# A change to a kernel

A Trainium2 kernel in raw Bass. Each change is traced through the code before it is run; then its result is given, and at the end why.

## The inputs

From the reference program:

~~~python
kernel_name = 'mk_decoder_postln_d2_seqx_r4_a55b09'
~~~

The reference program's inputs, by name, type and shape:

~~~text
x: float32 [4, 1024, 256]
ctx_1024: float32 [4, 77, 256]
L0_attn_rel_pos: float32 [1]
L0_attn_Wq: float32 [256, 256]
L0_attn_Wk: float32 [256, 256]
L0_attn_Wv: float32 [256, 256]
L0_attn_Wo: float32 [256, 256]
L0_xattn_W_out: float32 [256, 256]
L0_xattn_b_out: float32 [256]
L0_ffn_router_w: float32 [256, 64]
L0_ffn_router_b: float32 [64]
L0_ffn_w1: float32 [64, 256, 64]
L0_ffn_b1: float32 [64, 64]
L0_ffn_w2: float32 [64, 64, 256]
L0_ffn_b2: float32 [64, 256]
L0_ffn_sw1: float32 [2, 256, 512]
L0_ffn_sb1: float32 [2, 512]
L0_ffn_sw2: float32 [2, 512, 256]
L0_ffn_sb2: float32 [2, 256]
L1_attn_w_q: float32 [64, 256]
L1_attn_w_k: float32 [64, 256]
L1_attn_w_v: float32 [64, 256]
L1_attn_w_o: float32 [256, 64]
L1_attn_gate: float32 [1]
L1_attn_memory: float32 [64, 64]
L1_attn_memory_norm: float32 [64]
L1_xattn_W_q: float32 [256, 256]
L1_xattn_W_k: float32 [256, 256]
L1_xattn_W_v: float32 [256, 256]
L1_xattn_W_o: float32 [256, 256]
L1_xattn_b_o: float32 [256]
L1_ffn_router_w: float32 [8, 256]
L1_ffn_w_gate: float32 [8, 512, 256]
L1_ffn_w_up: float32 [8, 512, 256]
L1_ffn_w_down: float32 [8, 256, 512]
~~~

## The kernel

This version passes the check below. Parts that the changes do not touch are left out, as marked.

~~~python
from contextlib import ExitStack
import numpy as np
import concourse.bass as bass
from concourse import mybir
F32 = mybir.dt.float32
ALU = mybir.AluOpType
ACT = mybir.ActivationFunctionType
AX = mybir.AxisListType
P = 128
NB, SEQ, DM = 4, 1024, 256
NT = NB * SEQ
KC = DM // P
# ... lines 13 to 16 left out
RH, RD = 8, 32
MEM = 64
STEPS = SEQ // P
# ... lines 20 to 23 left out
K0 = 8
R0 = P
QUADS0 = -(-(NT * K0 // R0 + E0 - 1) // 4)
ROWS0 = 4 * QUADS0 * R0
CLEAR = 16
UNITS = ES * HS // P
# ... lines 30 to 35 left out
class Banks:
    def __init__(self, jobs, rings, uses):
        self.place, turn = {}, {r: 0 for r in rings}
        for job, ring in jobs:
            k = rings[ring][turn[ring] % len(rings[ring])]
            turn[ring] += 1
            self.place[job] = (k, uses.get(k, 0))
            uses[k] = uses.get(k, 0) + 1
def take(nc, sems, name):
    sems.append(nc.alloc_semaphore(name))
# ... lines 46 to 56 left out
class SharedExperts:
    def __init__(self, nc, ctx, sems):
        def sb(name, shape):
            return ctx.enter_context(nc.sbuf_tensor(f"shared_{name}", shape, F32))
        self.wide = ctx.enter_context(nc.psum_tensor("wide", [P, 4, 512], F32))
# ... lines 62 to 67 left out
    def load_rows(self, sp, src_t, s):
        for b in range(NB):
            at = b * SEQ + s * P
            sp.dma_start(self.sx[:, s % 2, :, b * P:(b + 1) * P],
                         src_t[:, at:at + P].rearrange("(c p) n -> p c n", p=P)).then_inc(self.sx_in[s % 2], 16)
# ... lines 73 to 103 left out
        self.eng, self.link = eng, link
    def __call__(self, ins):
        self.link.n += 1
        ins.then_inc(self.link.sem, 1)
        self.eng.wait_ge(self.link.sem, self.link.n)
class Rest:
    def __init__(self, nc, ctx, link):
        self.nc, self.link, self.begun = nc, link, False
        self.ones = ctx.enter_context(nc.sbuf_tensor("rest_ones", [P, 2, NB], F32))
    def __call__(self, pool):
        step = Step(pool, self.link)
        if not self.begun:
            self.begun = True
# ... lines 117 to 123 stand in the diff
        for stage, ahead, part in sequence:
# ... lines 125 to 137 stand in the diff
        out.append(job)
        for _ in range(behind.get(job, 0)):
            out.append(("unit", unit, 0))
            unit += 1
    assert unit == UNITS
    return out
def with_late(order):
    behind = [("x0t", 0, 1), ("sig", 0, 0), ("tri", 0, 1), ("num", 0, 1), ("ct", 0, 0), ("wo", 0, 1)]
    for i in range(4):
        behind += [("q", i, 1), ("mx", i, 1), ("mx", i, 3), ("num", i + 1, 1)]
    out = []
    for job in order:
        out.append(job)
        if job in behind:
            out.append(("late", STEPS * K0 + 1 - len(behind) + behind.index(job), 0))
    return out
# ... lines 154 to 169 stand in the diff
    ("ln2", 3, 0), ("put", 4, 0), ("lqk", 1, 0), ("mx", 2, 0), ("lv", 1, 0), ("sig", 1, 0), ("x2t", 3, 0),
    ("mx", 2, 1), ("x2t", 3, 1), ("kvt", 1, 0), ("rt", 3, 0), ("mx", 2, 2), ("tri", 1, 0), ("tri", 1, 1),
    ("mx", 2, 3), ("num", 1, 0), ("num", 1, 1), ("top", 3, 0), ("mt", 2, 0), ("up", 1, 0),
    ("sc", 2, 0), ("ct", 1, 0), ("x0t", 0, 0), ("x0t", 0, 1),
    ("sc", 2, 1), ("wo", 1, 0), ("wo", 1, 1), ("pv", 2, 0),
    ("sc", 2, 2), ("ln1", 1, 0), ("pv", 2, 1), ("sc", 2, 3), ("pv", 2, 2), ("pv", 2, 3),
]
def attention_phase(nc, sems, shared, layer, d, src, src_t, dst, dst_t, experts, prefetch, lists, slots, weights, page_ends,
# ... lines 178 to 184 stand in the diff
    E = experts
    R, K = (R0, K0) if first else (R1, K1)
    TS = NB * P
    with ExitStack() as ctx:
        def sb(name, shape, dt=F32):
            return ctx.enter_context(nc.sbuf_tensor(f"{name}_{layer}", shape, dt))
        def sem(name):
            return take(nc, sems, f"{name}_{layer}")
        wide = units.wide
        psum = {k: ctx.enter_context(nc.psum_tensor(f"bank{k}_{layer}", [P, 512], F32)) for k in range(4)}
        psum["w"] = wide
        ident = sb("ident", [P, P])
        head_mask = sb("head_mask", [P, P // XD])
# ... lines 198 to 204 left out
        wout = sb("wout", [P, KC, DM])
# ... lines 206 to 213 left out
        x1t = sb("x1t", [P, KC, TS])
        z2 = [sb("z2", [P, NB, DM])]
# ... lines 216 to 227 left out
        x2t = sb("x2t", [P, KC, TS])
# ... lines 229 to 233 left out
        before = sb("before", [P, P])
# ... lines 235 to 240 left out
        late = sb("late", [P, NB, E])
        chosen = sb("chosen", [P, NB, E])
        counts = sb("counts", [P, NB + 1, E])
        place = sb("place", [P, NB, E])
        slot = sb("slot", [P, NB, K])
        if first:
# ... lines 247 to 249 left out
            wo = sb("wo", [P, KC, DM])
# ... lines 251 to 255 left out
            b2 = sb("b2", [E, DM])
            sb2 = sb("sb2", [P, 2, DM])
            qk = units.sw1[:].rearrange("p c (a n) -> p (c a) n", a=2)
            v, kr = (units.sx[:, k].rearrange("p c (b n) -> p (c b) n", b=2) for k in range(2))
            prob = spare[:, 0:4096].rearrange("p (h n) -> p h n", h=2)
            z2 = [spare[:, n:n + 1024].rearrange("p (b n) -> p b n", b=NB) for n in (7168, 6144)] + z2
            zero = sb("zero", [P, DM])
# ... lines 263 to 266 left out
            x2s = sb("x2s", [P, NB, DM])
            rest = sb("rest", [P, NB, E])
            cw = sb("cw", [P, NB, E])
            cwt = sb("cwt", [E, TS])
            qt = x1t
        else:
            xt, qt = (units.sw2[:].rearrange("p (k c n) m -> p k c (n m)", k=2, c=KC)[:, k] for k in range(2))
            wlin = sb("wlin", [P, KC, 3, MEM])
            wo = sb("wo", [P, DM])
# ... lines 276 to 285 left out
            sig = sb("sig", [P, 2, 2, P])
# ... lines 287 to 295 left out
            x2 = units.sw1[:].rearrange("p k (b n) -> p k b n", b=NB)
# ... lines 297 to 300 left out
        full, free = shared.full, shared.free
# ... lines 302 to 305 left out
        xt_in = [sem(f"xt_in{k}") for k in range(2)] if first else None
# ... lines 307 to 309 left out
        x1b_done = sem("x1b_done")
        x2_done = sem("x2_done")
# ... lines 312 to 314 left out
        sent_rows = [sem(f"sent_rows{k}") for k in range(1 if first else 2)]
        mask_done = sem("mask_done")
        slot_done = sem("slot_done")
        scattered = [sem(f"scattered{k}") for k in range(3 if first else 2)]
        if first:
            cw_done = sem("cw_done")
            sent_cols = sem("sent_cols")
            sent_place, sent_cw = sem("sent_place"), sem("sent_cw")
            blank = [sem(f"blank{i}") for i in range(STEPS)]
# ... lines 324 to 327 left out
        def filled(eng, job):
            k, use = plan.place[job]
            eng.wait_ge(full[k], use + 1)
            return psum[k]
        def emptied(eng, job):
            k, use = plan.place[job]
            eng.wait_ge(free[k], use + 1)
        def empties(ins, job):
            ins.then_inc(free[plan.place[job][0]], 1)
        def col(t):
            return t.rearrange("(c p) n -> p c n", p=P)
        def blanks(i):
            most = [(NB * P * K0 * (n + 1) // R0 + E - 1) // CLEAR + 1 for n in range(STEPS)]
            return range(most[i - 1] if i else 0, most[i])
        def clearing(n):
            if n < 3:
                return [(0, at) for at in blanks(0)[n * 2:(n + 1) * 2]]
            return [(n - 2, at) for at in blanks(n - 2)] if n - 2 < STEPS else []
        loads = [(ident[:], d["ident"]), (head_mask[:], d["head_mask"]), (causal[:], d["causal"]),
                 (wout[:], col(d["wout"])), (bout[:], d["bout"]), (router[:], col(d["router"])),
                 (before[:], d["before"]), (ones_sq[:], d["ones_sq"]),
                 (ctx_t, d["ctx_t"].rearrange("b (c p) n -> p b c n", p=P))]
        if first:
            loads += [(wqk[:, :, 0:DM], col(d["wq"])), (wqk[:, :, DM:], col(d["wk"])), (wv[:], col(d["wv"])),
                      (wo[:], col(d["wo"])), (scale_qk[:, 0:2], d["decay_q"]), (decay_s[:], d["decay_s"]),
                      (block_mask[:], d["block_mask"]),
                      (router_b[:], d["router_b"].broadcast_to([P, E])), (b2[:], d["b2"]),
                      (sb2[:], d["sb2"]),
                      (ctx_rows, d["ctx"].rearrange("b k n -> k b n"))]
        else:
# ... lines 358 to 360 left out
            for h in range(2):
                rows_h = slice(h * MEM, (h + 1) * MEM)
                loads += [(wo[rows_h], d["wo1"]), (memory[rows_h, 0:MEM], d["memory"]),
# ... lines 364 to 370 left out
        def _(sp):
            def load(i):
                span = slice(i * P, (i + 1) * P)
                if kept:
                    of_rows, count = kept[i]
                    sp.wait_ge(of_rows, count)
                sp.dma_start(x[:, i % 2], src[:, span, :].rearrange("b s n -> s b n")).then_inc(x_in[i % 2], 16)
            def load_t(i):
                span = slice(i * P, (i + 1) * P)
                if first:
                    for b in range(NB):
                        sp.dma_start(xt[:, i % 2, :, b * P:(b + 1) * P],
                                     src_t[b, :, span].rearrange("(c p) n -> p c n", p=P)).then_inc(xt_in[i % 2], 16)
            begin_here(sp)
            load(0)
            load_t(0)
            for dst_ap, src_ap in loads:
                sp.dma_start(dst_ap, src_ap).then_inc(consts, 16)
            load(1)
            load_t(1)
            prefetch(sp, 0)
# ... lines 392 to 452 stand in the diff
                sp.wait_ge(sent_cols, 64 * STEPS)
                sp.wait_ge(sent_place, 16 * STEPS)
                sp.wait_ge(sent_cw, 16 * STEPS)
        @block.gpsimd
        def _(pool):
            step = Step(pool, shared.pool_step)
            def norm_scale(which, i):
                var, mean = mv[:, which, :, 1], mv[:, which, :, 0]
                pool.wait_ge(mv_done[which], 2 * (i + 1))
                step(nc.gpsimd.tensor_tensor(rs[:, which, 0], var, eps[:], ALU.add))
                nc.gpsimd.tensor_tensor(rs[:, which, 2], mean, minus[:], ALU.mult)
                step(nc.gpsimd.tensor_tensor(rs[:, which, 1], rs[:, which, 0], half[:], ALU.pow))
                nc.gpsimd.tensor_tensor(rs[:, which, 3], rs[:, which, 2], rs[:, which, 1], ALU.mult)\
# ... lines 466 to 471 left out
            if first:
                nc.gpsimd.memset(zero[:], 0.0).then_inc(pool_ready, 1)
            pool.wait_ge(pool_ready, POOL_READY - (2 if first else 0))
            if not first:
                for n in range(LATE, LATE + 3):
                    late_on_pool(pool, n)
            pool.wait_ge(consts, 16 * len(loads))
            if first:
                for n in range(ES):
                    nc.gpsimd.tensor_tensor(b2[:], b2[:], sb2[0:E, n], ALU.add).then_inc(pool_ready, 1)
                    pool.wait_ge(pool_ready, POOL_READY - 1 + n)
            for stage, i, part_no in order:
                if stage == "late":
# ... lines 485 to 490 stand in the diff
                    nc.gpsimd.tensor_tensor(x1b[:, i % ahead], x[:, i % 2], bout[:].unsqueeze(1).broadcast_to([P, NB, DM]), ALU.add)\
                        .then_inc(x1b_done, 1)
# ... lines 493 to 510 stand in the diff
                        if b == 2:
                            pool.wait_ge(scattered[i % 2], 16 * (NB * K1 * (i // 2) + b * K1))
                        for k in range(K1):
                            pool.indirect_dma_start(
                                out=lists, out_offset=bass.IndirectOffsetOnAxis(ap=slots[:, b, i, k:k + 1], axis=0),
                                in_=x2[:, i % 2, b, :], in_offset=None).then_inc(scattered[i % 2], 16)
            if first:
                pool.wait_ge(blank[STEPS - 1], 16 * len(blanks(STEPS - 1)))
        @block.scalar
        def _(act):
            def move(out, in_, job):
                empties(nc.scalar.activation(out, in_, ACT.Copy), job)
# ... lines 523 to 526 left out
            for job in order:
                stage, i, p = job
                pair = slice(2 * p, 2 * p + 2)
                if stage == "unit":
                    units.activate(nc, act, i, wide[:, 0])
                if stage in ("v", "kt"):
                    ps = filled(act, job)
                    move((v if stage == "v" else kr)[:, pair], ps[:].rearrange("p (b n) -> p b n", b=2), job)
                if stage == "mix":
                    ps = filled(act, job)
                    move(ot[:, :, p * 2 * P:(p + 1) * 2 * P], ps[:].rearrange("p (c n) -> p c n", c=KC), job)
                if stage in ("x0t", "x1t", "x2t"):
                    out = {"x0t": xt, "x1t": x1t, "x2t": x2t}[stage]
                    ps = filled(act, job)
                    if stage == "x2t" and first and i:
                        act.wait_ge(sent_cols, 64 * i)
                    move(out[:, :, p * 2 * P:(p + 1) * 2 * P].rearrange("p c (b n) -> p b c n", b=2),
                         ps[:].rearrange("p (b c n) -> p b c n", b=2, c=KC), job)
                if stage == "lqk":
                    if i:
                        act.wait_ge(sig_done, i)
                    ps = filled(act, job)
                    nc.scalar.activation(grow[:, 0], ps[:], ACT.Exp)
                    empties(nc.scalar.activation(grow[:, 1], ps[:], ACT.Relu), job)
                if stage == "lv":
                    move(vt[:], filled(act, job)[:, 0:2 * P], job)
                if stage == "kvt":
                    ps = filled(act, job)
                    nc.scalar.activation(sigk[:], ps[:, 0:NB * MEM].rearrange("p (b n) -> p b n", b=NB), ACT.Copy)
                    move(v[:, :, 0:MEM], ps[:, NB * MEM:].rearrange("p (b n) -> p b n", b=NB), job)
                if stage == "ct":
                    move(combt[:], filled(act, job)[:, 0:2 * P], job)
                if stage == "q":
                    move(qt[:, p], filled(act, job)[:], job)
                if stage == "mt":
                    move(peak_t[:], filled(act, job)[:], job)
                if stage == "sc":
                    ps = filled(act, job)
                    empties(nc.scalar.activation(pt[0:CTX, p % 2].rearrange("k (j n) -> k j n", j=4), ps[0:CTX],
                                                 ACT.Exp, scale=score_scale), job)
                if stage == "rt":
                    act.wait_ge(lg_done, i + 1)
                    nc.scalar.activation(ex[:], lg[:], ACT.Exp).then_inc(ex_done, 1)
                if stage == "cwt":
                    ps = filled(act, job)
                    move(cwt[:], ps[0:E], job)
                if stage == "ln1":
# ... lines 574 to 577 left out
                if stage == "ln2":
                    act.wait_ge(rstd[1], i + 1)
                    if not first and i >= 2:
                        act.wait_ge(scattered[i % 2], 16 * NB * K1 * (i // 2))
                        act.wait_ge(sent_rows[i % 2], 16 * (i // 2))
                    for b in range(NB):
                        nc.scalar.activation(z2[i % 3][:, b] if first else x2[:, i % 2, b], z2[i % len(z2)][:, b], ACT.Identity,
                                             bias=rs[:, 1, 3, b:b + 1], scale=rs[:, 1, 1, b:b + 1])\
                            .then_inc(x2_done, 1)
        @block.vector
        def _(dve):
            step = Step(dve, shared.dve_step)
# ... lines 590 to 594 left out
            def norm_sums(which, job, z, residual):
                stage, i, p = job
                if first or stage == "wout":
                    of = slice(2 * p, 2 * p + 2)
                    numbers = (2 * p, 2 * p + 1)
                else:
                    of = slice(p, NB, 2)
                    numbers = (p, p + 2)
                ps = filled(dve, job)
# ... lines 604 to 667 left out
            for job in order:
# ... lines 669 to 730 left out
                if stage == "wout":
                    dve.wait_ge(x1b_done, i + 1)
                    ago = 3 if first else 1
                    if i >= ago:
                        dve.wait_ge(x2_done, NB * (i + 1 - ago))
                        if first:
                            emptied(dve, ("b2", i - ago, 1))
                            filled(dve, ("x2t", i - ago, 1))
                            dve.wait_ge(scattered[i % 3], 16 * NB * K0 * (i // 3))
# ... lines 740 to 774 left out
                if stage == "top" and first:
# ... lines 776 to 780 left out
                    if i:
                        dve.wait_ge(sent_cw, 16 * i)
                    nc.vector.tensor_tensor(cw[:], rest[:], tsum[:, 1].unsqueeze(2).broadcast_to([P, NB, E]),
                                            ALU.mult).then_inc(cw_done, 1)
# ... lines 785 to 789 left out
                if stage == "top" and not first:
# ... lines 791 to 797 left out
                    nc.vector.tensor_tensor(weights[:, :, i, :], top8[:, :, 0:K1],
                                            tsum[:, 1].unsqueeze(2).broadcast_to([P, NB, K1]), ALU.mult)
# ... lines 800 to 805 left out
                if stage == "rank":
                    ps = filled(dve, job)
# ... lines 808 to 822 left out
                    if first and i:
                        dve.wait_ge(sent_place, 16 * i)
                    nc.vector.tensor_tensor(place[:], ranks, base[:].unsqueeze(1).broadcast_to([P, NB, E]), ALU.add)
                    empties(nc.vector.tensor_tensor(late[:], ranks, book[:, 3].unsqueeze(1)
                                                    .broadcast_to([P, NB, E]), ALU.is_ge), job)
# ... lines 828 to 831 left out
                    step(nc.vector.tensor_tensor(late[:], late[:], book[:, 2].unsqueeze(1)
                                                 .broadcast_to([P, NB, E]), ALU.mult))
                    step(nc.vector.tensor_tensor(place[:], place[:], late[:], ALU.add))
                    if first:
                        step(nc.vector.tensor_tensor(place[:], place[:], chosen[:], ALU.mult))
                        for b in range(NB):
                            ins = nc.vector.max(slot[:, b], place[:, b])
                        step(ins)
                    else:
                        step(nc.vector.tensor_tensor(placed[:], hot[:],
                                                     place[:].unsqueeze(2).broadcast_to([P, NB, K1, E]), ALU.mult))
                        step(nc.vector.tensor_reduce(slot[:], placed[:], AX.X, ALU.add))
                    nc.vector.tensor_copy(slots[:, :, i, :], slot[:]).then_inc(slot_done, 1)
# ... lines 845 to 847 left out
                if stage == "b2":
                    ps = filled(dve, job)
                    if i:
                        dve.wait_ge(sent_rows[0], 16 * i)
                    pair = slice(2 * p, 2 * p + 2)
                    empties(nc.vector.tensor_tensor(x2s[:, pair], ps[:].rearrange("p (b n) -> p b n", b=2),
                                                    z2[i % 3][:, pair], ALU.add), job)
        @block.tensor
        def _(pe):
            mm, tr = nc.tensor.matmul, nc.tensor.transpose
            def take_bank(job):
                k, use = plan.place[job]
# ... lines 860 to 862 left out
            def fills(ins, job):
                ins.then_inc(full[plan.place[job][0]], 1)
            def quarter(r):
                return slice(32 * r, 32 * (r + 1))
            def toks(b):
                return slice(b * P, (b + 1) * P)
# ... lines 869 to 883 left out
            for job in order:
                stage, i, p = job
                if stage == "unit":
                    if i == 0:
                        emptied(pe, ("sc", STEPS - 1, NB - 1))
                    units.inward(nc, pe, i, wide[:, 0])
                    if i:
                        units.outward(nc, pe, i - 1, [wide[:, 1], wide[:, 2]])
                if stage in MARKS:
                    continue
                if stage in ("tri", "num") or (stage == "wo" and not first):
                    if p:
                        continue
                    outs = [take_bank((stage, i, h)) for h in range(2)]
                else:
                    out = take_bank(job)
                if stage == "qk":
                    pe.wait_ge(xt_in[i % 2], 64 * (i // 2 + 1))
                    for c in range(KC):
# ... lines 903 to 908 stand in the diff
                                     start=c == 0, stop=c == KC - 1)
                    fills(ins, job)
                if stage == "kt":
                    for a in range(2, 4):
                        emptied(pe, ("qk", i, a))
                    for bb in range(2):
                        for c in range(KC):
                            ins = tr(out[:, (bb * KC + c) * P:(bb * KC + c + 1) * P], qk[:, 2 + c, toks(2 * p + bb)],
                                     ident[:])
                    fills(ins, job)
                if stage == "ret":
                    for a in range(4):
                        emptied(pe, ("qk", i, a))
                    for bb in range(2):
                        for g in range(2):
                            for r in range(4):
                                at = (bb * 2 + g) * P
                                ins = mm(out[:, r, at:at + P], qk[quarter(r), 2 + g, toks(2 * p + bb)],
                                         qk[quarter(r), g, toks(2 * p + bb)], start=True, stop=True)
                    fills(ins, job)
                if stage == "mix":
                    emptied(pe, ("v", i, p))
                    emptied(pe, ("ret", i, p))
                    pe.wait_ge(state_done, i + 1)
                    for bb in range(2):
                        b = 2 * p + bb
                        for g in range(2):
                            at = g * 2 * P + bb * P
                            for r in range(4):
                                mm(out[quarter(r), at:at + P], state[:, b, g, r], qk[:, g, toks(b)], start=True,
                                   stop=False, skip_group_check=True)
                            for r in range(4):
                                h = 4 * g + r
                                of = (r * 4 + bb * 2 + g) * P
                                ins = mm(out[quarter(r), at:at + P], v[:, b, h * RD:(h + 1) * RD],
                                         prob[:, p, of:of + P], start=False, stop=True, skip_group_check=True)
                    fills(ins, job)
                if stage == "up" and first:
                    for h in range(2):
                        emptied(pe, ("kt", i, h))
                        emptied(pe, ("v", i, h))
                    for b in range(NB):
                        for g in range(2):
                            for r in range(4):
                                h = 4 * g + r
                                at = (b * 2 + g) * RD
                                ins = mm(out[quarter(r), at:at + RD], kr[:, b, h * RD:(h + 1) * RD],
                                         v[:, b, h * RD:(h + 1) * RD], start=True, stop=True)
                    fills(ins, job)
                if stage == "wo" and first:
                    emptied(pe, ("mix", i, p))
                    for bb in range(2):
                        for c in range(KC):
                            ins = mm(out[:, bb * DM:(bb + 1) * DM], ot[:, c, toks(2 * p + bb)], wo[:, c],
                                     start=c == 0, stop=c == KC - 1)
                    fills(ins, job)
                if stage in ("x0t", "x1t", "x2t"):
                    if stage == "x0t":
                        pe.wait_ge(x_in[i % 2], 16 * (i // 2 + 1))
                    else:
                        pe.wait_ge(x1_done if stage == "x1t" else x2_done, NB * i + 2 * p + 2)
                    for bb in range(2):
                        b = 2 * p + bb
                        of = x[:, i % 2, b] if stage != "x2t" else z2[i % 3][:, b] if first else x2[:, i % 2, b]
# ... lines 973 to 987 left out
                if stage == "kvt":
                    pe.wait_ge(sig_done, i + 1)
                    emptied(pe, ("lv", i, 0))
                    for n, of in enumerate((sig[:, 1, 0], sig[:, 1, 1], vt[:, 0:P], vt[:, P:])):
                        ins = tr(out[:, n * P:(n + 1) * P], of, ident[:])
                    fills(ins, job)
                if stage == "tri":
                    pe.wait_ge(sig_done, i + 1)
                    for b in range(2):
                        for h in range(2):
                            lanes = slice(h * MEM, (h + 1) * MEM)
                            ins = mm(outs[h][:, b * P:(b + 1) * P], sig[lanes, 1, b], sig[lanes, 0, b], start=True,
# ... lines 1000 to 1002 left out
                if stage == "num":
                    if i:
                        emptied(pe, ("up", i - 1, 0))
# ... lines 1006 to 1073 left out
                if stage == "pv":
                    emptied(pe, ("sc", i, p))
                    for what in range(2):
                        for c in range(KC):
                            at = (what * KC + c) * P
# ... lines 1079 to 1109 left out
                if stage == "cwt":
                    pe.wait_ge(cw_done, i + 1)
# ... lines 1112 to 1132 left out
def feed_order():
    begun = -(-PAGES_OF_STEP[0] // 4)
    order, unit, eighth, weigh, to_send = [], [UNITS], [0], [0], []
# ... lines 1136 to 1178 left out
def feed_phase(nc, sems, shared_sems, d, w1, w_in, lists, page_ends, results, slots, weights, last_x2, last_slots, src, src_t, dst,
# ... lines 1180 to 1183 left out
    order = feed_order()
    with ExitStack() as ctx:
# ... lines 1186 to 1219 left out
        put = sem("put")
# ... lines 1221 to 1264 left out
        def gather(pool, c):
# ... lines 1266 to 1275 left out
            if c:
                shared_sems.rest(pool)
            if c >= NG:
                pool.wait_ge(summed, c - NG + 1)
            for b in range(NB):
                pool.indirect_dma_start(
                    out=picked[:, c % NG, b, :], out_offset=None,
                    in_=results[0:-(-PAGES_OF_STEP[s] // 4) * 4 * R0, :],
                    in_offset=bass.IndirectOffsetOnAxis(ap=slots[:, b, s, k:k + 1], axis=0)).then_inc(got[c % NG], 16)
# ... lines 1285 to 1332 left out
        def _(sp):
            def load_quad(j):
                if j >= NX:
                    sp.wait_ge(x_full, j - NX + 1)
                sp.dma_start(x[:, j % NX], rows_of(lists, j)).then_inc(x_in[j % NX], 16)
# ... lines 1338 to 1354 left out
            def load_route(s):
                sp.dma_start(routed[:], route[s].rearrange("a p n -> p a n")).then_inc(routed_in, 16)
            load_route(0)
            shared = 2
            for kind, n in order:
                if kind == "quad":
                    if n == 0:
                        for of_before, count in put_before:
                            sp.wait_ge(of_before, count)
                        sp.wait_ge(put, 16 * NB * K0)
# ... lines 1365 to 1389 left out
        def _(pool):
            of_last, count = placed
            pool.wait_ge(of_last, count)
            for b in range(NB):
                for k in range(K0):
                    if k % 4 == 0:
                        shared_sems.rest(pool)
                    pool.indirect_dma_start(
                        out=lists, out_offset=bass.IndirectOffsetOnAxis(ap=last_slots[:, b, k:k + 1], axis=0),
                        in_=last_x2[:, b, :], in_offset=None).then_inc(put, 16)
# ... lines 1400 to 1438 left out
        def _(dve):
# ... lines 1440 to 1444 left out
            def stage(j):
# ... lines 1446 to 1449 left out
                for g, e in enumerate(chosen):
                    nc.vector.tensor_copy(w1s[:, j % NW1, g // 2, g % 2], w1[:, :, bass.ds(e * H0, H0)]).then_inc(staged, 1)
# ... lines 1452 to 1481 left out
            for kind, n in order:
# ... lines 1483 to 1487 left out
                if kind == "weigh":
                    s, part = n // 6, n % 3
                    pair = slice(n % 6 // 3 * 2, n % 6 // 3 * 2 + 2)
                    place, cw = (routed[:, a].rearrange("p (b e) -> p b e", b=NB)[:, pair] for a in range(2))
                    if n:
                        dve.wait_ge(weighed, n)
                    else:
                        dve.wait_ge(put, 16 * NB * K0)
# ... lines 1496 to 1581 left out
def gated_order():
    at = {}
    def put(T, item):
# ... lines 1585 to 1600 left out
    order = []
# ... lines 1602 to 1604 left out
def gated_phase(nc, sems, shared, d, wg, wu, w_in, lists, page_ends, results, slots, weights, src, dst, block, over,
# ... lines 1606 to 1608 left out
    NX, NY, NG, NA, NW = 3, 3, 4, 3, 3
    UNITS1 = STEPS * NB
    order = gated_order()
    with ExitStack() as ctx:
# ... lines 1613 to 1618 left out
        gp, up = [wide[:, k] for k in range(2)], [wide[:, 2 + k] for k in range(2)]
# ... lines 1620 to 1662 left out
        def _(sp):
            def load(T):
                if T >= NX:
                    sp.wait_ge(x_full, T - NX + 1)
                sp.dma_start(x[:, T % NX], page(lists, T)).then_inc(x_in[T % NX], 16)
# ... lines 1668 to 1684 left out
            for kind, n in order:
# ... lines 1686 to 1692 left out
                if kind == "out":
# ... lines 1694 to 1697 left out
                    at = b * SEQ + s * P
                    sp.dma_start(dst[at:at + P, :], acc[:, s % NA, b]).then_inc(stored[s % NA], 16)
# ... lines 1700 to 1704 left out
        def _(pool):
            begin_here(pool)
            nc.gpsimd.memset(half[:], -0.5)
            nc.gpsimd.memset(eps[:], LN_EPS).then_inc(shared.ready, 1)
            pool.wait_ge(shared.ready, 2)
            def gather(u):
# ... lines 1711 to 1716 left out
                for k in range(K1):
                    pool.indirect_dma_start(
                        out=picked[:, u % NG, k, :], out_offset=None, in_=results[0:PAGES1_OF_STEP[s] * R1, :],
                        in_offset=bass.IndirectOffsetOnAxis(ap=slots[:, b, s, k:k + 1], axis=0)).then_inc(got[u % NG], 16)
# ... lines 1721 to 1748 left out
        def _(dve):
# ... lines 1750 to 1763 left out
            dve.wait_ge(shared.turned, 2)
            work(nc.vector.tensor_copy(expert_i[:], hp[0:1, 0:P]))
            assert step[0] == PLANNED, step
            def stage(T):
# ... lines 1768 to 1770 left out
                for n, w in enumerate((wg, wu)):
                    nc.vector.tensor_copy(ws[:, T % NW, n], w[:, :, bass.ds(e * H1, H1)]).then_inc(staged, 1)
# ... lines 1773 to 1779 left out
            for kind, n in order:
                if kind == "tile":
# ... lines 1782 to 1787 left out
                    nc.vector.tensor_tensor(h[:, n % 2], gate[:, n % 2], up[n % 2][:], ALU.mult).then_inc(h_done, 1)
# ... lines 1789 to 1814 left out
        def _(pe):
# ... lines 1816 to 1851 left out
            tr(hp[0:1, 0:P], of_page[:], ident[:]).then_inc(shared.turned, 1)
# ... lines 1853 to 1861 left out
def decoder(nc, a, out):
# ... lines 1863 to 1871 left out
    layer0.update(wq=a["L0_wq"], wk=a["L0_wk"], wv=a["L0_wv"], wo=a["L0_wo"], wout=a["L0_wout"], bout=a["L0_bout"],
                  router=a["L0_router"], router_b=a["L0_router_b"], b2=a["L0_b2"], sb2=a["L0_sb2"],
                  sw1=a["L0_sw1"], sw2=a["L0_sw2"], sb1=a["L0_sb1"])
    layer1 = {k: a[k] for k in ("ident", "head_mask", "ctx_t", "causal", "iota", "before", "ones_sq")}
    layer1.update(wq1=a["L1_mq"], wk1=a["L1_mk"], wv1=a["L1_mv"], wo1=a["L1_mo"], gate=a["L1_gate"],
                  memory=a["L1_memory"], mem_norm=a["L1_norm"], mem_norm_rows=a["L1_norm_rows"],
                  wq=a["L1_wq"], wk=a["L1_wk"], wv=a["L1_wv"], wout=a["L1_wout"], bout=a["L1_bout"],
                  router=a["L1_router"])
    with ExitStack() as ctx:
# ... lines 1881 to 1897 left out
        shared = Shared(nc, sems)
        shared.rest = Rest(nc, ctx, shared.pool_step)
        experts = SharedExperts(nc, ctx, sems)
        with nc.Block() as block:
            over, put_before, placed = attention_phase(
                nc, sems, shared, 0, layer0, a["x"], a["x_t"], res1, res1_t, E0, load_layer0, lists0, slots0, weights0, page_ends0,
                halves[1], route0, block, units=experts)
            last_x2 = halves[1][:, 6144:7168].rearrange("p (b n) -> p b n", b=NB)
            over, kept, late_on_pool, late_on_vector = feed_phase(
                nc, sems, shared, dict(w2=a["L0_w2"], b1=a["L0_b1"], ident=a["ident"], tile_no=a["dest"]), as_cols[0], w_in, lists0, page_ends0, results0,
                       slots0, weights0, last_x2, slots0[:, :, STEPS - 1], res1, res1_t, mid, halves[1], route0,
                       block, over, put_before, placed, sums_memory, experts)
            over, put_before = attention_phase(
                nc, sems, shared, 1, layer1, mid.rearrange("(b s) n -> b s n", b=NB), None, res2, None, E1, load_layer1,
                        lists0, slots1, weights1, page_ends1, block=block, over=over, kept=kept,
                            late_on_pool=late_on_pool, late_on_vector=late_on_vector, units=experts)
            gated_phase(nc, sems, shared, dict(wd=a["L1_wd"], ident=a["ident"], tile_no=a["dest"]), as_cols[0], as_cols[1], w_in,
                        lists0, page_ends1, results0, slots1, weights1, res2, out,
                        block, over, put_before, experts.wide)
def shape_constants():
    gamma = 1.0 - 2.0 ** (-5.0 - np.arange(RH))
    at = np.arange(P)
# ... lines 1920 to 1975 left out
~~~

## The check

Each version is built for the chip and then run in the instruction-level simulator with its race detector on. The run must end, and the outputs must be finite and agree with the reference within bounds. A version can fail by a data race, a semaphore race, a deadlock, NaN or inf, wrong values, a read of memory that it has not written, or a refusal by the build. The simulator fills memory that was never written with NaN and refuses most reads of bytes that still belong to an earlier tile. The race detector takes semaphore waits and drains, with what follows from them, as order. Queue order serves between TensorE's matmuls and transposes, except in the row-tile case below; on another engine it does not order a compute instruction's write after an earlier compute instruction's read, whatever the distance. It also counts as data races, when nothing orders them, two engines on one PSUM bank and 32-partition quadrant, reads included; two matmuls from different row tiles of one tiling mode into one bank and quadrant; and two Pool instructions in which different Q7 cores both read or both write the same 16 partitions, the cores being counted from each operand's start partition. A wait on an engine's compute instruction covers its earlier compute instructions. Most reads of SBUF or PSUM bytes last written under another tensor's name are refused, padding included.

## Change 1, to the kernel above

~~~diff
--- before.py
+++ after.py
@@ -117,7 +117,7 @@
             step(self.nc.gpsimd.memset(self.ones[:], 1.0))
         step(self.nc.gpsimd.tensor_tensor(self.ones[:, 1], self.ones[:, 0], self.ones[:, 0], ALU.pow))
 WIDE = ("ret", "mx", "sc")
-MARKS = ("ln1", "ln2", "top", "put", "sig", "late", "unit")
+MARKS = ("ln1", "ln2", "res", "top", "put", "sig", "late", "unit")
 def steady(sequence):
     order = []
     for n in range(STEPS + max(ahead for _, ahead, _ in sequence)):
@@ -125,13 +125,8 @@
             if 0 <= n - ahead < STEPS:
                 order.append((stage, n - ahead, part))
     return order
-def drained(order):
-    job = ("rank", STEPS - 2, 0)
-    order = [j for j in order if j != job]
-    order.insert(order.index(("wout", STEPS - 1, 1)) + 1, job)
-    return order
 def with_units(order):
-    behind = {("rank", STEPS - 2, 0): 2, ("x2t", STEPS - 1, 1): 1, ("rt", STEPS - 1, 0): 2, ("cwt", STEPS - 1, 0): 1,
+    behind = {("wout", STEPS - 1, 1): 2, ("x2t", STEPS - 1, 1): 1, ("rt", STEPS - 1, 0): 2, ("rank", STEPS - 1, 0): 1,
               ("b2", STEPS - 1, 1): 2}
     out, unit = [], 0
     for job in order:
@@ -154,16 +149,13 @@
 def bank_jobs(order):
     return [(job, "wide" if job[0] in WIDE else "narrow") for job in order if job[0] not in MARKS]
 SEQUENCE0 = [
-    ("x1t", 1, 0), ("x1t", 1, 1), ("ln2", 2, 0), ("put", 4, 1), ("qk", 0, 0),
-    ("mx", 1, 0), ("qk", 0, 1), ("mx", 1, 1), ("qk", 0, 2), ("mx", 1, 2), ("qk", 0, 3), ("mx", 1, 3),
-    ("v", 0, 0), ("x2t", 2, 0), ("x2t", 2, 1),
-    ("ret", 0, 0), ("rank", 3, 0), ("put", 3, 0), ("mt", 1, 0), ("v", 0, 1), ("kt", 0, 0),
-    ("sc", 1, 0), ("rt", 2, 0), ("kt", 0, 1),
-    ("ret", 0, 1), ("mix", 0, 0), ("pv", 1, 0), ("top", 2, 0),
-    ("sc", 1, 1), ("mix", 0, 1), ("wo", 0, 0),
-    ("sc", 1, 2), ("pv", 1, 1), ("up", 0, 0),
-    ("sc", 1, 3), ("wo", 0, 1), ("cwt", 2, 0), ("pv", 1, 2), ("wout", 1, 0), ("b2", 2, 0), ("b2", 2, 1),
-    ("pv", 1, 3), ("wout", 1, 1), ("ln1", 0, 0),
+    ("wo", 1, 0), ("wo", 1, 1), ("put", 3, 0), ("v", 0, 0), ("v", 0, 1), ("ln1", 1, 0),
+    ("wout", 2, 0), ("wout", 2, 1), ("cwt", 3, 0), ("put", 3, 1), ("qk", 0, 0), ("x1t", 1, 0), ("x1t", 1, 1),
+    ("mx", 1, 0), ("ln2", 2, 0), ("qk", 0, 1), ("b2", 3, 0), ("b2", 3, 1), ("mx", 1, 1), ("res", 1, 0), ("put", 3, 2),
+    ("qk", 0, 2), ("x2t", 2, 0), ("x2t", 2, 1), ("mx", 1, 2), ("put", 3, 3), ("qk", 0, 3), ("mx", 1, 3), ("put", 3, 4),
+    ("kt", 0, 0), ("ret", 0, 0), ("kt", 0, 1), ("put", 3, 5), ("mt", 1, 0), ("rt", 2, 0), ("put", 3, 6), ("put", 3, 7),
+    ("sc", 1, 0), ("mix", 0, 0), ("top", 2, 0), ("ret", 0, 1), ("pv", 1, 0), ("sc", 1, 1), ("mix", 0, 1), ("up", 0, 0),
+    ("rank", 2, 0), ("sc", 1, 2), ("pv", 1, 1), ("sc", 1, 3), ("pv", 1, 2), ("pv", 1, 3),
 ]
 SEQUENCE1 = [
     ("x1t", 2, 0), ("x1t", 2, 1), ("wout", 3, 0), ("wout", 3, 1), ("q", 2, 0), ("rank", 4, 0), ("q", 2, 1),
@@ -178,7 +170,7 @@
                     spare=None, route=None, block=None,
                     over=(), kept=(), late_on_pool=None, late_on_vector=None, units=None):
     first = layer == 0
-    order = with_units(drained(steady(SEQUENCE0))) if first else with_late(steady(SEQUENCE1))
+    order = with_units(steady(SEQUENCE0)) if first else with_late(steady(SEQUENCE1))
     prep_jobs = [] if first else [(("key", b, 0), "narrow") for b in range(NB)]
     plan = Banks(prep_jobs + bank_jobs(order), {"wide": ["w"], "narrow": [0, 1, 2, 3]}, shared.uses)
     score_scale = 1.0 if first else float(XD) ** -0.5
@@ -392,61 +384,62 @@
             if first:
                 sp.wait_ge(pool_ready, 3)
             out_rows = dst.rearrange("(b s) n -> s b n", b=NB)
-            for n in range(STEPS + 3):
-                i = n - 2 if first else n - 3
-                if first:
-                    for k, at in clearing(n):
-                        sp.dma_start(lists[at * CLEAR * R0:(at + 1) * CLEAR * R0, :].rearrange("(p t) n -> p t n", p=P),
-                                     zero[:].unsqueeze(1).broadcast_to([P, CLEAR * R0 // P, DM])).then_inc(blank[k], 16)
-                if first and n == 1:
+            for n in range(STEPS + 3 if first else 0):
+                for k, at in clearing(n):
+                    sp.dma_start(lists[at * CLEAR * R0:(at + 1) * CLEAR * R0, :].rearrange("(p t) n -> p t n", p=P),
+                                 zero[:].unsqueeze(1).broadcast_to([P, CLEAR * R0 // P, DM])).then_inc(blank[k], 16)
+                if n == 1:
                     sp.dma_start(units.sb1[:], d["sb1"]).then_inc(units.sb1_in, 16)
-                if first and n == STEPS:
-                    filled(sp, ("v", STEPS - 1, 1))
+                if 0 <= n - 3 < STEPS:
+                    emptied(sp, ("b2", n - 3, 0))
+                    emptied(sp, ("b2", n - 3, 1))
+                    sp.dma_start(out_rows[(n - 3) * P:(n - 2) * P], x2s[:]).then_inc(sent_rows[0], 16)
+                if 0 < n and n + 1 < STEPS:
+                    filled(sp, ("x1t", n - 1, 0))
+                    filled(sp, ("x1t", n - 1, 1))
+                    sp.wait_ge(x1b_done, n)
+                    load(n + 1)
+                if 0 <= n - 2 < STEPS:
+                    emptied(sp, ("x2t", n - 2, 0))
+                    emptied(sp, ("x2t", n - 2, 1))
+                    for b in range(NB):
+                        at = b * SEQ + (n - 2) * P
+                        sp.dma_start(dst_t[:, at:at + P].rearrange("(c p) n -> p c n", p=P),
+                                     x2t[:, :, b * P:(b + 1) * P]).then_inc(sent_cols, 16)
+                if n + 2 < STEPS:
+                    filled(sp, ("v", n, 1))
+                    filled(sp, ("qk", n, 3))
+                    load_t(n + 2)
+                if n == STEPS - 1:
+                    filled(sp, ("v", n, 1))
+                    filled(sp, ("qk", n, 3))
                     sp.dma_start(units.sw2[:], d["sw2"].rearrange("e (c p) n -> p (e c) n", p=P)).then_inc(units.sw2_in, 16)
-                    filled(sp, ("up", STEPS - 1, 0))
+                    filled(sp, ("up", n, 0))
                     for e in range(ES):
                         sp.dma_start(units.sw1[:, :, e * HS:(e + 1) * HS],
                                      d["sw1"][e].rearrange("(c p) n -> p c n", p=P)).then_inc(units.sw1_in, 16)
                     sp.wait_ge(sent_cols, 64 * 2)
                     for k in range(2):
                         units.load_rows(sp, dst_t, k)
-                if not first and n == 7:
+                if 0 <= n - 2 < STEPS:
+                    sp.wait_ge(cw_done, n - 1)
+                    sp.dma_start(route[n - 2, 1], cw[:].rearrange("p b e -> p (b e)")).then_inc(sent_cw, 16)
+                    sp.wait_ge(slot_done, n - 1)
+                    sp.dma_start(route[n - 2, 0], place[:].rearrange("p b e -> p (b e)")).then_inc(sent_place, 16)
+            for n in range(0 if first else STEPS + 3):
+                i = n - 3
+                if n == 7:
                     for of_rows, count in kept[-3:]:
                         sp.wait_ge(of_rows, count)
                     prefetch(sp, 1)
-                if not first and 2 <= n < STEPS:
+                if 2 <= n < STEPS:
                     filled(sp, ("x1t", n - 2, 0))
                     filled(sp, ("x1t", n - 2, 1))
                     sp.wait_ge(x1b_done, n - 1)
                     load(n)
-                if first and 1 <= i <= STEPS:
-                    sp.wait_ge(slot_done, i)
-                    sp.dma_start(route[i - 1, 0], place[:].rearrange("p b e -> p (b e)")).then_inc(sent_place, 16)
                 if 0 <= i < STEPS:
-                    span = slice(i * P, (i + 1) * P)
-                    if first:
-                        emptied(sp, ("x2t", i, 0))
-                        emptied(sp, ("x2t", i, 1))
-                        for b in range(NB):
-                            at = b * SEQ + i * P
-                            sp.dma_start(dst_t[:, at:at + P].rearrange("(c p) n -> p c n", p=P),
-                                         x2t[:, :, b * P:(b + 1) * P]).then_inc(sent_cols, 16)
-                        sp.wait_ge(cw_done, i + 1)
-                        sp.dma_start(route[i, 1], cw[:].rearrange("p b e -> p (b e)")).then_inc(sent_cw, 16)
-                        emptied(sp, ("b2", i, 0))
-                        emptied(sp, ("b2", i, 1))
-                        sp.dma_start(out_rows[span], x2s[:]).then_inc(sent_rows[0], 16)
-                    else:
-                        sp.wait_ge(x2_done, NB * (i + 1))
-                        sp.dma_start(out_rows[span], x2[:, i % 2]).then_inc(sent_rows[i % 2], 16)
-                if n + 2 < STEPS and first:
-                    filled(sp, ("v", n, 1))
-                    load_t(n + 2)
-                if first and 0 < n and n + 1 < STEPS:
-                    filled(sp, ("x1t", n - 1, 0))
-                    filled(sp, ("x1t", n - 1, 1))
-                    sp.wait_ge(x1b_done, n)
-                    load(n + 1)
+                    sp.wait_ge(x2_done, NB * (i + 1))
+                    sp.dma_start(out_rows[i * P:(i + 1) * P], x2[:, i % 2]).then_inc(sent_rows[i % 2], 16)
             for k, done in enumerate(sent_rows):
                 sp.wait_ge(done, 16 * len(range(k, STEPS, len(sent_rows))))
             if first:
@@ -485,6 +478,7 @@
                     late_on_pool(pool, i)
                 if stage == "ln1":
                     norm_scale(0, i)
+                if stage == ("res" if first else "ln1"):
                     pool.wait_ge(x1_done, NB * (i + 1))
                     if i >= ahead:
                         emptied(pool, ("wout", i - ahead, 1))
@@ -493,18 +487,16 @@
                 if stage == "ln2":
                     norm_scale(1, i)
                 if stage == "put" and first and i < STEPS - 1:
-                    pool.wait_ge(slot_done, i + 1)
-                    pool.wait_ge(blank[i], 16 * len(blanks(i)))
-                    for b in range(NB):
-                        if b and i == STEPS - 2:
-                            shared.rest(pool)
-                        elif b:
-                            landed = K0 * NB * (i // 3) + (5 * b if part_no == 0 else 5 * NB + (K0 - 5) * b)
-                            pool.wait_ge(scattered[i % 3], 16 * landed)
-                        for k in range(0, 5) if part_no == 0 else range(5, K0):
-                            pool.indirect_dma_start(
-                                out=lists, out_offset=bass.IndirectOffsetOnAxis(ap=slots[:, b, i, k:k + 1], axis=0),
-                                in_=z2[i % 3][:, b, :], in_offset=None).then_inc(scattered[i % 3], 16)
+                    if part_no == 0:
+                        pool.wait_ge(slot_done, i + 1)
+                        pool.wait_ge(blank[i], 16 * len(blanks(i)))
+                    else:
+                        shared.rest(pool)
+                    b, at = part_no // 2, 4 * (part_no % 2)
+                    for k in range(at, at + 4):
+                        pool.indirect_dma_start(
+                            out=lists, out_offset=bass.IndirectOffsetOnAxis(ap=slots[:, b, i, k:k + 1], axis=0),
+                            in_=z2[i % 3][:, b, :], in_offset=None).then_inc(scattered[i % 3], 16)
                 if stage == "put" and not first:
                     pool.wait_ge(slot_done, i + 1)
                     for b in range(NB):
@@ -903,6 +895,7 @@
                         ins = mm(out[:], wqk[:, c, p * P:(p + 1) * P], xt[:, i % 2, c], start=c == 0, stop=c == KC - 1)
                     fills(ins, job)
                 if stage == "v":
+                    pe.wait_ge(xt_in[i % 2], 64 * (i // 2 + 1))
                     for bb in range(2):
                         for c in range(KC):
                             ins = mm(out[:, bb * DM:(bb + 1) * DM], xt[:, i % 2, c, toks(2 * p + bb)], wv[:, c],
~~~

### Trace

1. Hunks in order.
   - `MARKS` gains `"res"`. `drained` goes. `with_units` hangs its units behind wout, x2t, rt, rank and b2 of step 7.
   - `SEQUENCE0` is rewritten. `rank` moves to lag 2, `cwt`/`b2` to lag 3, `wo`/`ln1` to lag 1 and `wout` to lag 2; `put` has 8 parts at lag 3.
   - SP splits into one loop per layer and reorders stores of x2s, x2t, cw, place and loads of x, xt.
   - Pool moves the x1b add to `res` and splits the scatters into 8 parts of 4, with `shared.rest` in place of the `scattered` waits.
   - PE `v` gains an `xt_in` wait.

2. Job counts. `steady` puts (stage, n - lag) in trip n, for n = 0..10. Narrow jobs per step, old: x1t 2, qk 4, v 2, x2t 2, rank 1, mt 1, kt 2, rt 1, mix 2, pv 4, wo 2, up 1, cwt 1, wout 2, b2 2 = 29. New: the same stages, also 29. Wide: ret 2, mx 4, sc 4 in both. Unit counts are 2+1+2+1+2 = 8, as in the old dictionary, so `assert unit == UNITS` holds. Every engine walks the same `order`, so a wait on an earlier job in it cannot close a cycle. `res` has no bank and PE skips it through `MARKS`.

3. Units and wide. Unit 0 comes after wout(7,1), trip 9. The last wide jobs are sc(7,3) in trip 8, and PE waits `emptied(pe, ("sc", STEPS - 1, NB - 1))`. SP loads sw1 over `qk` and sx over `v`/`kr` after `filled(sp, ("up", n, 0))`, n = 7. On PE, up(7) follows kt, ret and mix of 7, the printed readers, and matmuls complete in program order as the Trainium skill's TensorE page states. Closed.

4. xt. `v` now precedes `qk`. Does v(n) read xt too early? The added `pe.wait_ge(xt_in[i % 2], 64 * (i // 2 + 1))` covers it: 64 for n = 0, 128 for n = 2, four DMAs of 16 each. Is xt overwritten too early? `load_t(n + 2)` waits both v(n,1) and qk(n,3), the last readers. The sw2 load repeats both waits.

5. x and x1b. ln1(n-1) and res(n-1) are in trip n. `res` waits `x1_done` at NB*(i+1), then, past the start, wout(i - ahead,1). The value of `ahead` is on a left-out line; with 1 it asks for wout(n-2,1), which stands earlier in trip n, and larger values ask for older jobs. wout(i) in trip i+2 waits x1b_done i+1, produced in trip i+1. `load(n + 1)` waits x1t(n-1) and x1b_done n, so x slot (n-1)%2 is free, and is issued for wo(n+1), trip n+2.

6. rs and mv. Could Pool overwrite rs[:,0] while ScalarE still reads it? ln1(i+1) in trip i+2 follows res(i), which waited for all four x1_done of step i. For rs[:,1], ln2(n-2) follows put(n-3,0), whose slot_done comes from rank(n-3); that follows x2t(n-3,1) on PE, which waited x2_done 4(n-3)+4. For ln2(7) the preceding put is of step 6, which is not skipped. For mv[0], DVE handles mx(i) in trip i+1 before wo(i+1); mx needs x1t, then x1_done, then rstd, hence Pool's read. For mv[1], rt(i) in trip i+2 precedes wout(i+1) in trip i+3. The DVE lines themselves are partly left out.

7. The z2 ring of three. wout(i) is in trip i+2. It waits x2_done for i-3, b2(i-3,1), x2t(i-3,1) and `scattered[i % 3]` at 16*32*(i//3). The puts of i-3 and b2(i-3) are in trip i. For i = 3, put(0,0..7) are all in trip 3 and wout(3) in trip 5: no cycle. Parts give b = 0..3 and k = 0..3 or 4..7, so 8 * 4 = 32 scatters, matching NB*K0. The threshold is the full total issued so far on that semaphore, since put(i) follows wout(i), so no partial count can meet it.

8. Scatters without the old waits: is something newly unordered? They write rows of `lists` chosen by distinct slots. The removed waits sat between b groups, but the passing code replaced them with `shared.rest` for step 6, and its feed phase scatters in fours the same way with differing rows. Each part reads z2[i%3] and slots after the part-0 slot_done wait on the same Pool queue; parts 1..7 come later in that queue. `rest` writes only its own ones tile, each instruction waited through `Step` on the shared link, whose count only Pool advances.

9. blank. put(0) in trip 3 needs blanks(0), issued by SP trips 0..2. put(i) in trip i+3 needs blanks(i), issued at the head of SP trip i+2, whose predecessor tail needs rank(i-1) in trip i+1. Consistent.

10. cw. cwt(n-3) reads cw in trip n, and top(n-2) rewrites it later in that trip. Does DVE know PE has read it? DVE's b2(n-3) precedes top(n-2) and waits `filled`, which PE posts after cwt(n-3). The DMA side is `sent_cw` 16*i. place: rank(i) waits `sent_place` 16*i, sent at the tail of SP trip i+1, one trip earlier. chosen: rank(i) on DVE precedes top(i+1).

11. SP order, middle trip n = 5: b2(2), load(6) after res(4), x2t(3), load_t(7), cw(3), place(3); all are jobs of trip 5. Reverse waits ask for older sends: b2(2) wants sent_rows 32, issued by SP trip 4; x2t(3) wants sent_cols 192, SP trip 4; top(3) wants sent_cw 48, SP trip 4. Trip 7 blocks on up(7), a job of trip 7, then sent_cols 128; each x2t(i) move waited 64*i before its own sends, so 128 means steps 0 and 1 landed. Trip 10 sends x2s(7). Nothing waits forward.

12. State and other buffers. mix waits state_done i+1; up(i-1) is a trip earlier. `up` follows mix(i,1), so the state rewrite by DVE after filled(up) is behind PE's reads. Layer 1's SP loop keeps prefetch, load and store in the former sequence; `res` falls back to `ln1` there.

13. Weighing. The riskiest new accesses are the cw rewrite, closed by b2's `filled` before top, and the scatters without landing waits, closed for the ring by wout's full `scattered` count. What remains is hidden DVE lines that might lean on the old order, such as scratch shared between stages. Nothing printed shows a fault, so the forecast is that the version passes.

Verdict before the run: it passes the check (chance of passing: 80 in 100).

### Result

The version passed the check. It also gave the right result on a Trainium2 chip.

## Why change 1 passed

A near version failed with a data race:

~~~text
RaceCondition: Single-core race (core 0)
READ(shared_sw2) without proper synchronization with prior op WRITE(shared_sw2) that updates xt_in1_0 to 16, but this READ only waited on xt_in1_0 >= 0. The prior op is SDMA packets on HWDGE queue of SP (qSPDynamicHW) engines 0,1,2,3,4,5,6,7,8,9,10,11,12,13,14,15 (#26 on engine 0).
Prior Instruction I-78 :  SP DMACopy out=[dt.float32@shared_sw2_set+1024:[[2048, 128], [512, 2], [1, 128]]] in=[dt.float32@in_x_t_set+128:[[1024, 128], [131072, 2], [1, 128]]] queue=qSPDynamicHW mode=Copy oob_is_err=True cce_op=AluOpType.bypass single_packet=False ant_dge_precooked=True  update:S[xt_in1_0]+=16
[cut]
~~~

From that version to this one:

~~~diff
--- before.py
+++ after.py
@@ -896,4 +896,5 @@
                     fills(ins, job)
                 if stage == "v":
+                    pe.wait_ge(xt_in[i % 2], 64 * (i // 2 + 1))
                     for bb in range(2):
                         for c in range(KC):
~~~

The easiest break is the read of `xt` by stage `v`. In the kernel before the change only `qk` waited, with `pe.wait_ge(xt_in[i % 2], 64 * (i // 2 + 1))`. `qk` of a step stood before `v` of that step in TensorE's queue, so its wait also covered `v`. The new `SEQUENCE0` puts `("v", 0, 0), ("v", 0, 1)` ahead of `("qk", 0, 0)`, so that cover is gone, and the change gives `v` the same wait itself.

The near version lacks only this line. Its message names a read of `shared_sw2` that waited on `xt_in1_0 >= 0`, against a DMA that takes the semaphore to 16. The destination offset 1024 and the source offset 128 fit the first of the four copies of `load_t(1)`. The reader is not printed; it is likely `v` of step 1, which needs all four copies, 64. Why slot 1 is reported and not slot 0 is not shown.

The rule comes from the code and the message: a read of data that SP's DMA loads needs a wait, earlier on its queue, from which that DMA's completion follows, here one for the full count of `xt_in`. The Trainium skill's DMA page likewise makes the completion semaphore the ordering available. Reuse is held by `filled(sp, ("v", n, 1))` with `filled(sp, ("qk", n, 3))` before `load_t(n + 2)`.

The trace in hindsight. The forecast was right. Step 4 decided it: it saw that `v` now precedes `qk`, quoted the added wait, and recounted 64 for step 0 and 128 for step 2; the near version's run confirms that this line is needed. No step's conclusion is false here; step 2's "Every engine walks the same `order`" is too wide, since SP runs its own loop, which step 11 checks. Step 5 left `ahead` open because its line is left out, steps 6 and 12 lean on DVE lines partly left out, and step 2 sets the unit count 8 beside the old dictionary since `UNITS` has unprinted factors. The pass settles these doubts for the simulator, including the scratch shared between stages raised in step 13; the correct chip result shows no harm there.

To carry over. When a reordering puts a consumer of DMA data ahead of the job whose wait used to cover it on the same queue, check that a wait from which that DMA's completion follows still stands ahead of the consumer on its queue, its own or an earlier one, and that the buffer's refill waits for every reader, whichever comes last.
